# A change to a kernel

A Trainium2 kernel in raw Bass for eight cores. Each change is traced through the code before it is run; then its result is given, and at the end why.

## The inputs

From the reference program:

~~~python
kernel_name = 'mk_seq_postln_d1_jaxref_1024_cbb286'
def setup_inputs(seed: int = 0):
    np.random.seed(seed)
    _w = jnp.asarray
    def _L0_attn_setup():
        import jax, jax.numpy as jnp
        import numpy as np
        D_IN, W_POS = (1024, 128)
        POS2_, POS3_, SCR4_ = (144, 272, 403)
        B, S = (4, 4096)
        def _make_params():
            w_q = np.zeros((W_POS + 1, D_IN), dtype=np.float32)
            b_q = -np.ones(W_POS + 1, dtype=np.float32)
            for k in range(W_POS):
                w_q[k, POS3_ + k] = 2.0
            b_q[W_POS] = 1.0
            w_k = np.zeros((W_POS + 1, D_IN), dtype=np.float32)
            b_k = -np.ones(W_POS + 1, dtype=np.float32)
            for k in range(W_POS):
                w_k[k, POS2_ + k] = 2.0
            b_k[W_POS] = 0.0
            w_v = np.zeros((D_IN, D_IN), dtype=np.float32)
            b_v = np.zeros(D_IN, dtype=np.float32)
            b_v[SCR4_] = 1.0
            k_0 = np.zeros(W_POS + 1, dtype=np.float32)
            k_0[W_POS] = float(W_POS - 1)
            v_0 = np.zeros(D_IN, dtype=np.float32)
            return {k: jnp.asarray(v) for k, v in dict(w_q=w_q, b_q=b_q, w_k=w_k, b_k=b_k, w_v=w_v, b_v=b_v, k_0=k_0, v_0=v_0).items()}
        key = jax.random.key(seed)
        inp = {'x': jax.random.normal(key, (B, S, D_IN), dtype=jnp.float32)}
        inp.update(_make_params())
        return inp
    _L0_attn_in = _L0_attn_setup()
    def _L0_ffn_setup():
        import jax, jax.numpy as jnp
        import numpy as np
        ALPHA = 1.0
        key = jax.random.key(seed)
        ks = jax.random.split(key, 7)
        B, S, IN, OUT = (8, 8192, 1024, 1024)
        RANK, DDIM, UDIM = (4, 100, 50)
        return {'hidden_states': jax.random.normal(ks[0], (B, S, IN), dtype=jnp.float32), 'W': jax.random.normal(ks[1], (OUT, IN), dtype=jnp.float32) * 0.02, 'b': jax.random.normal(ks[2], (OUT,), dtype=jnp.float32) * 0.02, 'lora_down': jax.random.normal(ks[3], (RANK, DDIM), dtype=jnp.float32) * 0.1, 'lora_up': jax.random.normal(ks[4], (UDIM, RANK), dtype=jnp.float32) * 0.1, 'down_aux': jax.random.normal(ks[5], (DDIM, IN), dtype=jnp.float32) * 0.03, 'up_aux': jax.random.normal(ks[6], (OUT, UDIM), dtype=jnp.float32) * 0.03}
    _L0_ffn_in = _L0_ffn_setup()
    _d = {
        "L0_attn_x": _L0_attn_in["x"],
        "L0_attn_w_q": _L0_attn_in["w_q"],
        "L0_attn_b_q": _L0_attn_in["b_q"],
        "L0_attn_w_k": _L0_attn_in["w_k"],
        "L0_attn_b_k": _L0_attn_in["b_k"],
        "L0_attn_w_v": _L0_attn_in["w_v"],
        "L0_attn_b_v": _L0_attn_in["b_v"],
        "L0_attn_k_0": _L0_attn_in["k_0"],
        "L0_attn_v_0": _L0_attn_in["v_0"],
        "L0_ffn_W": _L0_ffn_in["W"],
        "L0_ffn_b": _L0_ffn_in["b"],
        "L0_ffn_lora_down": _L0_ffn_in["lora_down"],
        "L0_ffn_lora_up": _L0_ffn_in["lora_up"],
        "L0_ffn_down_aux": _L0_ffn_in["down_aux"],
        "L0_ffn_up_aux": _L0_ffn_in["up_aux"],
    }
    _x0 = _d["L0_attn_x"]
    _d["L0_attn_x"] = jax.random.normal(jax.random.fold_in(jax.random.key(seed), 1), (8, 2048, 1024), dtype=_x0.dtype)
    del _x0
    return _d
~~~

## The kernel

This version passes the check below. Parts that the changes do not touch are left out, as marked.

~~~python
import numpy as np
import concourse.bass as bass
import concourse.mybir as mybir
from concourse.bass_utils import run_bass_kernel_spmd
F32 = mybir.dt.float32
BF16 = mybir.dt.bfloat16
AX = mybir.AxisListType.X
OP = mybir.AluOpType
AF = mybir.ActivationFunctionType
S = 2048
D = 1024
NT = 16
ND = 8
EPS = 1e-5
WQ = 288
NS = 8
NWARM = 18
NFILL = 4
VU = ([(t, 0) for t in range(8)] + [(t, 1) for t in range(8)]
      + [(t, n) for t in range(8, NT) for n in range(2)])
VBANK = [u % 8 for u in range(16)] + [4 + u % 4 for u in range(16)]
VPREV = [max([p for p in range(u) if VBANK[p] == VBANK[u]], default=-1) for u in range(32)]
def build_nc():
    nc = bass.Bass("TRN2", target_bir_lowering=False)
    x_d = nc.dram_tensor("x", [S, D], F32, kind="ExternalInput")
    xP_d = nc.dram_tensor("xP", [16, 128, 1024], F32, kind="ExternalInput")
    wqkP_d = nc.dram_tensor("wqkP", [2, 128, 4 * WQ], F32, kind="ExternalInput")
    bcols_d = nc.dram_tensor("bcols", [128, 3], F32, kind="ExternalInput")
    wvP_d = nc.dram_tensor("wvP", [8, 128, 1024], F32, kind="ExternalInput")
    bvb_d = nc.dram_tensor("bvb", [128, D], F32, kind="ExternalInput")
    k0m_d = nc.dram_tensor("k0m", [128, 32], F32, kind="ExternalInput")
    k0e_d = nc.dram_tensor("k0e", [128, 164], F32, kind="ExternalInput")
    v0b_d = nc.dram_tensor("v0b", [128, D], F32, kind="ExternalInput")
    bb_d = nc.dram_tensor("bb", [128, D], F32, kind="ExternalInput")
    WT_d = nc.dram_tensor("WT", [D, D], F32, kind="ExternalInput")
    da_d = nc.dram_tensor("da", [100, D], F32, kind="ExternalInput")
    uaT_d = nc.dram_tensor("uaT", [50, D], F32, kind="ExternalInput")
    ldT_d = nc.dram_tensor("ldT", [100, 32], F32, kind="ExternalInput")
    lu_d = nc.dram_tensor("lu", [50, 32], F32, kind="ExternalInput")
    out_d = nc.dram_tensor("out", [S, D], F32, kind="ExternalOutput")
    sink_d = nc.dram_tensor("sink", [4, 512], F32, kind="Internal")
    top = [16512]
    def at(name, cols, dt, off):
        return nc.alloc_sbuf_tensor_at(name, [128, cols], dt, offset=off)
    def region(nbytes):
        off = top[0]
        top[0] += (nbytes + 31) // 32 * 32
        return off
    XT = at("XT", ND * S, BF16, region(ND * S * 2))
    WV = at("WV", ND * D, BF16, region(ND * D * 2))
    WQK = at("WQK", ND * WQ, BF16, region(ND * WQ * 2))
    o_stg = region(49152)
    STG = [at(f"stg{i}", 1024, F32, o_stg + i * 4096) for i in range(12)]
    PT = [at(f"pt{i}", S, BF16, o_stg + i * 4096) for i in range(4)]
    RING = [at(f"ring{i}", D, F32, o_stg + 16384 + i * 4096) for i in range(NS)]
    VH = at("VH", NT * D, BF16, region(NT * D * 2))
    QT = at("QT", S, BF16, region(S * 2))
    KT = at("KT", S, BF16, region(S * 2))
    KB = at("KB", S, BF16, region(S * 2))
    KE = at("KE", 512, BF16, region(1024))
    P = [at(f"p{i}", S, BF16, region(S * 2)) for i in range(2)]
    o_we = region(ND * D * 2)
    WEFF = at("WEFF", ND * D, BF16, o_we)
    WQS = at("WQS", ND * WQ, F32, o_we)
# ... lines 65 to 67 left out
    DAB = at("DAB", D, BF16, o_x1t)
    UAB = at("UAB", D, BF16, o_x1t + D * 2)
    BVB = at("BVB", D, F32, region(D * 4))
    V0B = at("V0B", D, F32, region(D * 4))
    BB = at("BB", D, F32, region(D * 4))
    VT = at("VT", D, F32, region(D * 4))
    AB = at("AB", D, BF16, region(D * 2))
    UB = at("UB", 512, BF16, region(1024))
    LDB = at("LDB", 32, BF16, region(64))
    LUB = at("LUB", 32, BF16, region(64))
    SK = at("SK", 512, F32, region(2048))
    WZ = at("WZ", 512, BF16, region(1024))
    K0M = at("K0M", 32, BF16, region(64))
    K0E = at("K0E", 164, BF16, region(352))
    QC = at("QC", 16, F32, region(64))
    BCOL = at("BCOL", 3, F32, region(32))
    EPSC = at("EPSC", 1, F32, region(32))
    M2 = at("M2", 32, F32, region(128))
    NM = at("NM", 16, F32, region(64))
    PS = at("PS", 16, F32, region(64))
    LACC = at("LACC", 16, F32, region(64))
    LS = at("LS", 16, F32, region(64))
    RLH = at("RLH", 16, F32, region(64))
    ST = at("ST", 24, F32, region(96))
    SQ = at("SQ", D, BF16, region(D * 2))
    SY = at("SY", 32, F32, region(128))
    SZ = at("SZ", 32, F32, region(128))
# ... lines 95 to 106 left out
    PB = nc.alloc_psum_tensor("PB", [128, 4096], F32)
    def bank(b, n=1):
        return PB[:, b * 512:(b + n) * 512]
    sem = nc.alloc_semaphore
    q_wqk = [sem(f"q_wqk{i}") for i in range(2)]
    q_xp = [sem(f"q_xp{i}") for i in range(16)]
    q_wv = [sem(f"q_wv{i}") for i in range(8)]
    q_bcol, q_bvb, q_v0b, q_bb, q_k0, q_srow, q_sk = (
        sem(n) for n in ("q_bcol", "q_bvb", "q_v0b", "q_bb", "q_k0", "q_srow", "q_sk"))
    t_kb, t_qc, v_kb, v_qc = (sem(n) for n in ("t_kb", "t_qc", "v_kb", "v_qc"))
    a_sq1, a_sq2, v_sy, v_sz = (sem(n) for n in ("a_sq1", "a_sq2", "v_sy", "v_sz"))
    q_lora, q_w = sem("q_lora"), sem("q_w")
# ... lines 119 to 121 left out
    q_out = [sem(f"q_out{i}") for i in range(NS)]
    t_qk, t_e2, t_sink, t_v, t_s = (sem(n) for n in ("t_qk", "t_e2", "t_sink", "t_v", "t_s"))
    t_lora, t_ct, t_pv, t_ffn = (sem(n) for n in ("t_lora", "t_ct", "t_pv", "t_ffn"))
    v_init, v_xp, v_wv, v_v, v_nm = (
        sem(n) for n in ("v_init", "v_xp", "v_wv", "v_v", "v_nm"))
    v_rl, v_y, v_weff, v_z, v_ag2 = (
        sem(n) for n in ("v_rl", "v_y", "v_weff", "v_z", "v_ag2"))
    a_wqk, a_wv, a_xp, a_qk, a_e2, a_sk, a_exp, a_ps = (
        sem(n) for n in ("a_wqk", "a_wv", "a_xp", "a_qk", "a_e2", "a_sk", "a_exp", "a_ps"))
    a_lora, a_ln1, a_r1, a_n1, a_x1b, a_ln2, a_r2, a_n2, a_out = (
        sem(n) for n in ("a_lora", "a_ln1", "a_r1", "a_n1", "a_x1b", "a_ln2", "a_r2", "a_n2",
                         "a_out"))
    v_mn1, v_mn2, v_out = (sem(n) for n in ("v_mn1", "v_mn2", "v_out"))
    g_dv, g_xb, g_vt, g_xs, g_x1, g_yb = (sem(n) for n in ("g_dv", "g_xb", "g_vt", "g_xs", "g_x1", "g_yb"))
    with nc.Block() as blk:
        @blk.sync
        def _(sy):
            def load_x(k, slot):
                sy.dma_start(STG[slot][:, :], xP_d[k, :, :]).then_inc(q_xp[k], 16)
            def load_wv(k, slot):
                sy.dma_start(STG[slot][:, :], wvP_d[k, :, :]).then_inc(q_wv[k], 16)
# ... lines 143 to 169 left out
            def store(k):
                sy.wait_ge(a_out, k + 1)
                sy.dma_start(out_d[k * 128:(k + 1) * 128, :],
                             RING[k % NS][:, :]).then_inc(q_out[k % NS], 16)
# ... lines 174 to 199 left out
        def _(te):
            def warm(n):
                for _ in range(n):
                    te.matmul(bank(7), WZ[:, 0:128], WZ[:, :], start=True, stop=True)
            def qk(sc):
                bq, bk = (2, 3) if sc % 2 == 1 else (0, 1)
                if sc == 0:
                    te.wait_ge(a_wqk, 2)
                    te.wait_ge(v_v, 10)
                elif sc == 1:
                    te.wait_ge(v_v, 12)
                elif sc == 2:
                    te.wait_ge(a_qk, 2)
                else:
                    te.wait_ge(v_xp, 8)
                    te.wait_ge(a_qk, 4)
                for c in range(ND):
                    rhs = XT[:, c * S + sc * 512:c * S + (sc + 1) * 512]
                    iq = te.matmul(bank(bq), WQK[:, c * WQ:c * WQ + 128], rhs,
                                   start=(c == 0), stop=(c == ND - 1))
                    ik = te.matmul(bank(bk), WQK[:, c * WQ + 128:c * WQ + 256], rhs,
                                   start=(c == 0), stop=(c == ND - 1))
                iq.then_inc(t_qk, 1)
                ik.then_inc(t_qk, 1)
            def vmm(u, c):
                t, n = VU[u]
                return te.matmul(bank(VBANK[u]),
                                 XT[:, c * S + t * 128:c * S + (t + 1) * 128],
                                 WV[:, c * D + n * 512:c * D + (n + 1) * 512],
                                 start=(c == 0), stop=(c == ND - 1))
            def vblocks(us, p):
                if p < 3:
                    for c in (2 * p, 2 * p + 1):
                        for u in us:
                            vmm(u, c)
                else:
                    for u in us:
                        vmm(u, 6)
                        vmm(u, 7).then_inc(t_v, 1)
            def vfirst():
                for p in range(4):
                    te.wait_ge(a_xp, p + 1)
                    te.wait_ge(v_wv, p + 1)
                    vblocks(range(0, 4), p)
                    if p < 3:
                        warm(NFILL)
                for p in range(4):
                    te.wait_ge(v_xp, p + 1)
                    vblocks(range(4, 8), p)
                for p in range(4):
                    te.wait_ge(a_wv, p + 1)
                    if p == 0:
                        for c in (0, 1):
                            for u in range(8, 12):
                                if c == 0:
                                    te.wait_ge(v_v, u - 7)
                                vmm(u, c)
                        for c in (0, 1):
                            for u in range(12, 16):
                                if c == 0:
                                    te.wait_ge(v_v, u - 7)
                                vmm(u, c)
                    else:
                        vblocks(range(8, 16), p)
            def vunit(u):
                te.wait_ge(v_v, VPREV[u] + 1)
                for c in range(ND):
                    ins = vmm(u, c)
                ins.then_inc(t_v, 1)
            def e2():
                te.wait_ge(a_xp, 8)
                te.wait_ge(v_xp, 8)
                te.wait_ge(v_v, 13)
                for c in range(ND):
                    for n in range(4):
                        ins = te.matmul(PB[32 * n:32 * n + 32, 2048:2560],
                                        WQK[:, c * WQ + 256:c * WQ + 288],
                                        XT[:, c * S + n * 512:c * S + (n + 1) * 512],
                                        start=(c == 0), stop=(c == ND - 1),
                                        tile_position=(0, 32 * n))
                ins.then_inc(t_e2, 1)
            def k_spread():
                te.wait_ge(a_e2, 1)
                te.wait_ge(q_k0, 32)
                te.wait_ge(v_v, 16)
                for n in range(4):
                    ins = te.matmul(bank(4 + n), K0E[32 * n:32 * n + 2, 32:160],
                                    KE[32 * n:32 * n + 2, :], start=True, stop=True,
                                    tile_position=(32 * n, 0))
                ins.then_inc(t_kb, 1)
            def q_columns():
                te.wait_ge(a_qk, 6)
                for m in range(4):
                    ins = te.matmul(bank(0)[:, 4 * m:4 * m + 4], KE[:, m * 128:(m + 1) * 128],
                                    K0E[:, 160:164], start=True, stop=True)
                ins.then_inc(t_qc, 1)
            def sinks():
                te.wait_ge(v_qc, 1)
                te.wait_ge(a_qk, 8)
                for n in range(4):
                    te.matmul(PB[32 * n:32 * n + 32, 512:1024], K0M[:, :],
                              QT[:, n * 512:(n + 1) * 512], start=True, stop=False,
                              tile_position=(0, 32 * n))
                for n in range(4):
                    ins = te.matmul(PB[32 * n:32 * n + 32, 512:1024], K0E[32 * n:32 * n + 2, 0:32],
                                    KE[32 * n:32 * n + 2, :], start=False, stop=True,
                                    tile_position=(32 * n, 32 * n))
                ins.then_inc(t_sink, 1)
            def lora():
                te.wait_ge(a_sk, 1)
                te.wait_ge(q_lora, 64)
                for h in range(2):
                    for n in range(2):
                        te.matmul(PB[32 * n:32 * n + 32, h * 512:(h + 1) * 512], LDB[0:100, :],
                                  DAB[0:100, h * 512:(h + 1) * 512], start=True, stop=True,
                                  tile_position=(0, 32 * n))
                for n in range(2):
                    ins = te.matmul(PB[32 * n:32 * n + 32, 1024:1536], LUB[0:50, :],
                                    UAB[0:50, n * 512:(n + 1) * 512], start=True, stop=True,
                                    tile_position=(0, 32 * n))
                ins.then_inc(t_lora, 1)
            def scores(j):
                te.wait_ge(a_exp, j) if j >= 1 else te.wait_ge(v_weff, 4)
                for n in range(4):
                    ins = te.matmul(bank(n), QT[:, j * 128:(j + 1) * 128],
                                    KT[:, n * 512:(n + 1) * 512], start=True, stop=True)
                ins.then_inc(t_s, 1)
            def ct(c):
                if c == 0:
                    te.wait_ge(a_lora, 1)
                elif 2 <= c < 4:
                    te.wait_ge(v_weff, c - 1)
                elif c == 4:
                    te.wait_ge(v_v, 32)
                elif c > 4:
                    te.wait_ge(v_weff, c)
                b = 2 * (c % 2) if c < 4 else 6
                for n in range(2):
                    ins = te.matmul(bank(b + n), AB[32 * n:32 * n + 4, c * 128:(c + 1) * 128],
                                    UB[32 * n:32 * n + 4, :], start=True, stop=True,
                                    tile_position=(32 * n, 0))
                ins.then_inc(t_ct, 1)
            def pv(i, n):
                if n == 0:
                    te.wait_ge(q_pt[i % 2], 16 * (i // 2 + 1))
                te.wait_ge(v_y, 2 * (i - 1) + n + 1) if i >= 1 else te.wait_ge(v_v, 31 + n)
                for c in range(NT):
                    ins = te.matmul(bank(4 + n), PT[i % 4][:, c * 128:(c + 1) * 128],
                                    VH[:, c * D + n * 512:c * D + (n + 1) * 512],
                                    start=(c == 0), stop=(c == NT - 1))
                ins.then_inc(t_pv, 1)
            def ffn(i, n):
                if n == 0:
                    te.wait_ge(q_x1t[i % 2], 16 * (i // 2 + 1))
                if i == 0:
                    te.wait_ge(v_weff, ND)
                else:
                    te.wait_ge(v_z, 2 * (i - 1) + n + 1)
                for c in range(ND):
                    ins = te.matmul(bank(6 + n), X1T[i % 4][:, c * 128:(c + 1) * 128],
                                    WEFF[:, c * D + n * 512:c * D + (n + 1) * 512],
                                    start=(c == 0), stop=(c == ND - 1))
                ins.then_inc(t_ffn, 1)
            def ffn_end():
                i = NT - 1
                te.wait_ge(v_y, 2 * i + 1)
                for q, dst in ((2, bank(7)[:, 0:256]), (3, bank(4)[:, 0:256])):
                    if q == 2:
                        te.wait_ge(v_z, 2 * (i - 1) + 2)
                    for c in range(ND):
                        ins = te.matmul(dst, X1T[i % 4][:, c * 128:(c + 1) * 128],
                                        WEFF[:, c * D + q * 256:c * D + (q + 1) * 256],
                                        start=(c == 0), stop=(c == ND - 1))
                    ins.then_inc(t_ffn, 1)
            te.wait_ge(v_init, 1)
            warm(NWARM)
            vfirst()
            qk(0)
            qk(1)
            e2()
            qk(2)
            k_spread()
            qk(3)
            q_columns()
            te.wait_ge(v_kb, 1)
            vunit(16)
            sinks()
            for u in range(17, 21):
                vunit(u)
            lora()
            vunit(21)
            ct(0)
            ct(1)
            vunit(22)
            ct(2)
            vunit(23)
            ct(3)
            vunit(24)
            scores(0)
            for u in range(25, 29):
                vunit(u)
            scores(1)
            for u in range(29, 32):
                vunit(u)
            for i in range(NT):
                if i + 2 < NT:
                    scores(i + 2)
                pv(i, 0)
                if i < 2:
                    ct(4 + 2 * i)
                pv(i, 1)
                if i < 2:
                    ct(5 + 2 * i)
                elif i < NT - 2:
                    ffn(i - 2, 0)
                    ffn(i - 2, 1)
            for i in range(NT - 4, NT - 1):
# ... lines 417 to 421 left out
        def _(ve):
            ve.memset(WZ[:, :], 0.0).then_inc(v_init, 1)
            ve.memset(EPSC[:, :], EPS / 4).then_inc(v_init, 1)
            def cast_wv(k):
# ... lines 426 to 431 left out
            def cast_x(k, slot):
                sc, p = divmod(k, 4)
                ve.wait_ge(q_xp[k], 16)
                ve.tensor_copy(
                    XT[:, :].rearrange("p (c w) -> p c w",
                                       c=ND)[:, 2 * p:2 * p + 2, sc * 512:(sc + 1) * 512],
                    STG[slot][:, :].rearrange("p (c w) -> p c w", c=2)).then_inc(v_xp, 1)
            def vevac(u):
                t, n = VU[u]
                ve.wait_ge(t_v, u + 1)
                ve.tensor_copy(VH[:, t * D + n * 512:t * D + (n + 1) * 512],
                               bank(VBANK[u])).then_inc(v_v, 1)
            def smax(j):
                ve.wait_ge(t_s, j + 1)
                ve.scalar_tensor_tensor(bank(0, 4), KB[:, :], QC[:, j:j + 1], bank(0, 4),
                                        OP.mult, OP.add)
                ve.drain()
                ve.reduce_max(M2[:, 2 * j:2 * j + 1], bank(0, 4), axis=AX)
                ve.drain()
                if j == 0:
                    ve.wait_ge(q_sk, 16)
                ve.tensor_reduce(NM[:, j:j + 1], M2[:, 2 * j:2 * j + 2], axis=AX, op=OP.max,
                                 negate=True).then_inc(v_nm, 1)
            def row_sum(j):
                ve.wait_ge(a_ps, j + 1)
                ve.tensor_scalar(LS[:, j:j + 1], LACC[:, j:j + 1], PS[:, j:j + 1], 2.0,
                                 OP.add, OP.mult)
                ve.drain()
                ve.reciprocal(RLH[:, j:j + 1], LS[:, j:j + 1]).then_inc(v_rl, 1)
            def y_half(i, n):
                sl = slice(n * 512, (n + 1) * 512)
                ve.wait_ge(t_pv, 2 * i + n + 1)
                if n == 0:
                    ve.wait_ge(g_xs, i + 1)
                ve.scalar_tensor_tensor(RING[i % NS][:, sl], bank(4 + n), RLH[:, i:i + 1],
                                        RING[i % NS][:, sl], OP.mult, OP.add,
                                        accum_out=SY[:, 2 * i + n:2 * i + n + 1]
                                        ).then_inc(v_y, 1)
            def mean1(i):
                ve.wait_ge(v_y, 2 * i + 2)
                ve.tensor_scalar(MN1[:, i:i + 1], SY[:, 2 * i:2 * i + 1],
                                 SY[:, 2 * i + 1:2 * i + 2], -1.0 / D,
                                 OP.add, OP.mult).then_inc(v_mn1, 1)
            def weff(c):
                ve.wait_ge(t_ct, c + 1)
                if c == 0:
                    ve.wait_ge(q_w, 128)
                ve.tensor_tensor(WEFF[:, c * D:(c + 1) * D],
                                 bank(2 * (c % 2) if c < 4 else 6, 2),
                                 WEFF[:, c * D:(c + 1) * D], OP.add).then_inc(v_weff, 1)
            def z_half(i, n):
                sl = slice(n * 512, (n + 1) * 512)
                ve.wait_ge(t_ffn, 2 * i + n + 1)
                if n == 0:
                    ve.wait_ge(g_yb, i + 1)
                ve.scalar_tensor_tensor(RING[i % NS][:, sl], bank(6 + n), 1.0,
                                        RING[i % NS][:, sl], OP.mult, OP.add,
                                        accum_out=SZ[:, 2 * i + n:2 * i + n + 1]
                                        ).then_inc(v_z, 1)
            def mean2(i):
                ve.wait_ge(v_z, 2 * i + 2)
                ve.tensor_scalar(MN2[:, i:i + 1], SZ[:, 2 * i:2 * i + 1],
                                 SZ[:, 2 * i + 1:2 * i + 2], -1.0 / D,
                                 OP.add, OP.mult).then_inc(v_mn2, 1)
            def z_end():
# ... lines 497 to 512 left out
                ve.tensor_scalar(RING[i % NS][:, 512:1024], RING[i % NS][:, 512:1024],
                                 MV2[:, 0:1], R2[:, i:i + 1],
                                 OP.subtract, OP.mult).then_inc(v_out, 1)
            for p in range(4):
                cast_wv(p)
# ... lines 518 to 521 left out
                vevac(u)
            for p in range(4):
                cast_x(12 + p, 8 + p)
            ve.wait_ge(t_kb, 1)
            ve.tensor_copy(KB[:, :], bank(4, 4)).then_inc(v_kb, 1)
            ve.wait_ge(t_qc, 1)
            ve.tensor_copy(QC[:, :].rearrange("p (n m) -> p m n", n=4),
                           bank(0)[:, 0:16].rearrange("p (m n) -> p m n", m=4)).then_inc(v_qc, 1)
            for u in range(16, 22):
                vevac(u)
            weff(0)
            weff(1)
            vevac(22)
            weff(2)
            vevac(23)
            weff(3)
            vevac(24)
            ve.wait_ge(v_qc, 1)
            smax(0)
            vevac(25)
            vevac(26)
            row_sum(0)
            vevac(27)
            vevac(28)
            smax(1)
            for u in range(29, 32):
                vevac(u)
            row_sum(1)
            for i in range(NT):
                if i + 2 < NT:
                    smax(i + 2)
                y_half(i, 0)
                if i < 2:
                    weff(4 + 2 * i)
                y_half(i, 1)
                mean1(i)
                if i + 2 < NT:
                    row_sum(i + 2)
                if i < 2:
                    weff(5 + 2 * i)
                elif i < NT - 2:
                    z_half(i - 2, 0)
                    z_half(i - 2, 1)
                    mean2(i - 2)
# ... lines 566 to 571 left out
        def _(ac):
            ac.preload_act_table_set("natural_log_exp_and_others")
            def cast_wqk(h):
                ac.wait_ge(q_wqk[h], 16)
                ac.activation(WQK[:, 4 * h * WQ:4 * (h + 1) * WQ],
                              WQS[:, 4 * h * WQ:4 * (h + 1) * WQ], AF.Copy).then_inc(a_wqk, 1)
# ... lines 578 to 584 left out
            def cast_x(k, slot):
                sc, p = divmod(k, 4)
                ac.wait_ge(q_xp[k], 16)
                ac.activation(
                    XT[:, :].rearrange("p (c w) -> p c w",
                                       c=ND)[:, 2 * p:2 * p + 2, sc * 512:(sc + 1) * 512],
                    STG[slot][:, :].rearrange("p (c w) -> p c w", c=2),
                    AF.Copy).then_inc(a_xp, 1)
            def qk_evac(sc):
                bq, bk = (2, 3) if sc % 2 == 1 else (0, 1)
                if sc == 0:
                    ac.wait_ge(q_bcol, 16)
                ac.wait_ge(t_qk, 2 * sc + 2)
                ac.activation(QT[:, sc * 512:(sc + 1) * 512], bank(bq), AF.Identity,
                              bias=BCOL[:, 0:1], scale=1.0).then_inc(a_qk, 1)
                ac.activation(KT[:, sc * 512:(sc + 1) * 512], bank(bk), AF.Identity,
                              bias=BCOL[:, 1:2], scale=1.0).then_inc(a_qk, 1)
            def pexp(j):
                ac.wait_ge(v_nm, j + 1)
                if j >= 2:
                    ac.wait_ge(q_pt[j % 2], 16 * (j // 2))
                ac.activation(P[j % 2][:, :], bank(0, 4), AF.Exp, bias=NM[:, j:j + 1], scale=1.0,
                              accum_out=LACC[:, j:j + 1]).then_inc(a_exp, 1)
                ac.activation(PS[:, j:j + 1], M2[:, 2 * j + 1:2 * j + 2], AF.Exp,
                              bias=NM[:, j:j + 1], scale=1.0).then_inc(a_ps, 1)
            def rstd1(i):
                ac.wait_ge(v_mn1, i + 1)
# ... lines 612 to 625 left out
            def x1b(i):
                ac.wait_ge(a_n1, i + 1)
                ac.activation(X1B[i % 2][:, :], RING[i % NS][:, :], AF.Identity,
                              bias=NM1[:, i:i + 1], scale=R1[:, i:i + 1]).then_inc(a_x1b, 1)
# ... lines 630 to 649 left out
            def norm2(i):
                ac.wait_ge(a_n2, i + 1)
                w = D if i < NT - 1 else 512
                ac.activation(RING[i % NS][:, 0:w], RING[i % NS][:, 0:w], AF.Identity,
                              bias=NM2[:, i:i + 1], scale=R2[:, i:i + 1]).then_inc(a_out, 1)
# ... lines 655 to 662 left out
            for sc in range(2):
                qk_evac(sc)
            ac.wait_ge(t_e2, 1)
            ac.activation(KE[:, :], bank(4), AF.Identity,
                          bias=BCOL[:, 2:3], scale=1.0).then_inc(a_e2, 1)
            for sc in range(2, 4):
                qk_evac(sc)
            ac.wait_ge(t_sink, 1)
            ac.activation(SK[:, :], bank(1), AF.Copy).then_inc(a_sk, 1)
            ac.wait_ge(a_sk, 1)
            ac.dma_start(sink_d[:, :], SK[0:128:32, :]).then_inc(q_srow, 16)
            ac.wait_ge(t_lora, 1)
            ac.activation(AB[0:64, :], PB[0:64, 0:1024], AF.Copy)
            ac.activation(UB[0:64, :], PB[0:64, 1024:1536], AF.Copy).then_inc(a_lora, 1)
            ac.wait_ge(q_srow, 16)
            ac.dma_start(M2[:, :].rearrange("p (j k) -> p j k", k=2)[:, :, 1],
                         sink_d.rearrange("n (j p) -> p (n j)", p=128),
                         allow_slow_non_contiguous=True).then_inc(q_sk, 16)
            pexp(0)
            pexp(1)
            ac.wait_ge(v_init, 2)
            for i in range(NT):
                if 3 <= i < NT - 1:
                    rstd2(i - 3)
# ... lines 687 to 698 left out
        def _(g):
            g.wait_ge(a_wqk, 2)
            g.wait_ge(v_xp, 8)
            g.wait_ge(a_xp, 8)
            g.dma_start(K0M[:, :], k0m_d[:, :]).then_inc(q_k0, 16)
            g.dma_start(K0E[:, :], k0e_d[:, :]).then_inc(q_k0, 16)
            g.dma_start(DAB[0:100, :], da_d[:, :]).then_inc(q_lora, 16)
            g.dma_start(UAB[0:50, :], uaT_d[:, :]).then_inc(q_lora, 16)
            g.dma_start(LDB[0:100, :], ldT_d[:, :]).then_inc(q_lora, 16)
            g.dma_start(LUB[0:50, :], lu_d[:, :]).then_inc(q_lora, 16)
            for c in range(ND):
                g.dma_start(WEFF[:, c * D:(c + 1) * D],
                            WT_d[c * 128:(c + 1) * 128, :]).then_inc(q_w, 16)
            g.wait_ge(q_sk, 16)
            for i in range(NS):
                g.dma_start(RING[i][:, :], x_d[i * 128:(i + 1) * 128, :]).then_inc(q_x[i], 16)
            def add_bv(i):
                g.wait_ge(q_x[i], 16)
                g.tensor_tensor(RING[i % NS][:, :], RING[i % NS][:, :], BVB[:, :],
                                OP.add).then_inc(g_xb, 1)
            def add_sink(i):
                add_bv(i)
# ... lines 721 to 751 left out
_NC_CACHE = {}
def pieces(a, blocks):
    v = a.reshape(blocks, 512, 4, 2, 128).transpose(0, 2, 4, 3, 1)
    return np.ascontiguousarray(v.reshape(blocks * 4, 128, 1024))
def kernel(**inp):
# ... lines 757 to 763 left out
    k0 = np.asarray(inp["L0_attn_k_0"], dtype=np.float32)
    v0 = np.asarray(inp["L0_attn_v_0"], dtype=np.float32)
    W = np.asarray(inp["L0_ffn_W"], dtype=np.float32)
# ... lines 767 to 773 left out
    wqkT[:, 128:256] = wk[:128].T
    wqkT[:, 256] = wk[128]
    wqkT[:, 257] = wq[128]
    bcols = np.zeros((128, 3), dtype=np.float32)
    bcols[:, 0] = bq[:128]
    bcols[:, 1] = bk[:128]
    bcols[0::32, 2] = bk[128]
    bcols[1::32, 2] = bq[128]
    k0m = np.zeros((128, 32), dtype=np.float32)
    k0m[:, 0] = k0[:128]
    k0e = np.zeros((128, 164), dtype=np.float32)
    k0e[1::32, 0] = k0[128]
    k0e[0::32, 32:160] = 1.0
    for n in range(4):
        k0e[32 * n + 1, 160 + n] = 1.0
    ldT = np.zeros((100, 32), dtype=np.float32)
    ldT[:, 0:4] = ld.T
    luT = np.zeros((50, 32), dtype=np.float32)
    luT[:, 0:4] = lu
    common = dict(
        wqkP=np.ascontiguousarray(
            wqkT.reshape(2, 4, 128, WQ).transpose(0, 2, 1, 3).reshape(2, 128, 4 * WQ)),
        bcols=bcols,
        wvP=pieces(wv, 2),
        bvb=np.ascontiguousarray(np.tile(bv[None, :], (128, 1))),
        k0m=k0m,
        k0e=k0e,
        v0b=np.ascontiguousarray(np.tile(v0[None, :], (128, 1))),
        bb=np.ascontiguousarray(np.tile(b[None, :], (128, 1))),
        WT=np.ascontiguousarray(W.T),
# ... lines 804 to 812 left out
    for core in range(8):
# ... lines 814 to 821 left out
~~~

## The check

Each version is built for the chip and then run in the instruction-level simulator with its race detector on. The run must end, and the outputs must be finite and agree with the reference within bounds. A version can fail by a data race, a semaphore race, a deadlock, NaN or inf, wrong values, a read of memory that it has not written, or a refusal by the build. The simulator fills memory that was never written with NaN and refuses most reads of bytes that still belong to an earlier tile.

## Change 1, to the kernel above

~~~diff
--- before.py
+++ after.py
@@ -18,18 +18,20 @@
 NFILL = 4
 VU = ([(t, 0) for t in range(8)] + [(t, 1) for t in range(8)]
       + [(t, n) for t in range(8, NT) for n in range(2)])
-VBANK = [u % 8 for u in range(16)] + [4 + u % 4 for u in range(16)]
+VBANK = [u % 8 for u in range(16)] + [4] + [4 + u % 4 for u in range(15)]
+VACT = (18, 19, 22, 23, 24, 25, 26, 27, 30, 31)
+VDONE = [sum((w in VACT) == (u in VACT) for w in range(u + 1)) for u in range(32)]
 VPREV = [max([p for p in range(u) if VBANK[p] == VBANK[u]], default=-1) for u in range(32)]
 def build_nc():
     nc = bass.Bass("TRN2", target_bir_lowering=False)
     x_d = nc.dram_tensor("x", [S, D], F32, kind="ExternalInput")
     xP_d = nc.dram_tensor("xP", [16, 128, 1024], F32, kind="ExternalInput")
     wqkP_d = nc.dram_tensor("wqkP", [2, 128, 4 * WQ], F32, kind="ExternalInput")
-    bcols_d = nc.dram_tensor("bcols", [128, 3], F32, kind="ExternalInput")
+    bcols_d = nc.dram_tensor("bcols", [128, 4], F32, kind="ExternalInput")
     wvP_d = nc.dram_tensor("wvP", [8, 128, 1024], F32, kind="ExternalInput")
     bvb_d = nc.dram_tensor("bvb", [128, D], F32, kind="ExternalInput")
-    k0m_d = nc.dram_tensor("k0m", [128, 32], F32, kind="ExternalInput")
-    k0e_d = nc.dram_tensor("k0e", [128, 164], F32, kind="ExternalInput")
+    k0m_d = nc.dram_tensor("k0m", [128, 2], F32, kind="ExternalInput")
+    pick_d = nc.dram_tensor("pick", [128, 132], F32, kind="ExternalInput")
     v0b_d = nc.dram_tensor("v0b", [128, D], F32, kind="ExternalInput")
     bb_d = nc.dram_tensor("bb", [128, D], F32, kind="ExternalInput")
     WT_d = nc.dram_tensor("WT", [D, D], F32, kind="ExternalInput")
@@ -38,7 +40,6 @@
     ldT_d = nc.dram_tensor("ldT", [100, 32], F32, kind="ExternalInput")
     lu_d = nc.dram_tensor("lu", [50, 32], F32, kind="ExternalInput")
     out_d = nc.dram_tensor("out", [S, D], F32, kind="ExternalOutput")
-    sink_d = nc.dram_tensor("sink", [4, 512], F32, kind="Internal")
     top = [16512]
     def at(name, cols, dt, off):
         return nc.alloc_sbuf_tensor_at(name, [128, cols], dt, offset=off)
@@ -75,12 +76,11 @@
     UB = at("UB", 512, BF16, region(1024))
     LDB = at("LDB", 32, BF16, region(64))
     LUB = at("LUB", 32, BF16, region(64))
-    SK = at("SK", 512, F32, region(2048))
     WZ = at("WZ", 512, BF16, region(1024))
-    K0M = at("K0M", 32, BF16, region(64))
-    K0E = at("K0E", 164, BF16, region(352))
+    K0M = at("K0M", 2, BF16, region(32))
+    PICK = at("PICK", 132, BF16, region(288))
     QC = at("QC", 16, F32, region(64))
-    BCOL = at("BCOL", 3, F32, region(32))
+    BCOL = at("BCOL", 4, F32, region(32))
     EPSC = at("EPSC", 1, F32, region(32))
     M2 = at("M2", 32, F32, region(128))
     NM = at("NM", 16, F32, region(64))
@@ -111,8 +111,8 @@
     q_wqk = [sem(f"q_wqk{i}") for i in range(2)]
     q_xp = [sem(f"q_xp{i}") for i in range(16)]
     q_wv = [sem(f"q_wv{i}") for i in range(8)]
-    q_bcol, q_bvb, q_v0b, q_bb, q_k0, q_srow, q_sk = (
-        sem(n) for n in ("q_bcol", "q_bvb", "q_v0b", "q_bb", "q_k0", "q_srow", "q_sk"))
+    q_bcol, q_bvb, q_v0b, q_bb, q_k0 = (
+        sem(n) for n in ("q_bcol", "q_bvb", "q_v0b", "q_bb", "q_k0"))
     t_kb, t_qc, v_kb, v_qc = (sem(n) for n in ("t_kb", "t_qc", "v_kb", "v_qc"))
     a_sq1, a_sq2, v_sy, v_sz = (sem(n) for n in ("a_sq1", "a_sq2", "v_sy", "v_sz"))
     q_lora, q_w = sem("q_lora"), sem("q_w")
@@ -122,12 +122,12 @@
     q_out = [sem(f"q_out{i}") for i in range(NS)]
     t_qk, t_e2, t_sink, t_v, t_s = (sem(n) for n in ("t_qk", "t_e2", "t_sink", "t_v", "t_s"))
     t_lora, t_ct, t_pv, t_ffn = (sem(n) for n in ("t_lora", "t_ct", "t_pv", "t_ffn"))
-    v_init, v_xp, v_wv, v_v, v_nm = (
-        sem(n) for n in ("v_init", "v_xp", "v_wv", "v_v", "v_nm"))
+    v_init, v_xp, v_wv, v_v, v_nm, v_sk, a_v = (
+        sem(n) for n in ("v_init", "v_xp", "v_wv", "v_v", "v_nm", "v_sk", "a_v"))
     v_rl, v_y, v_weff, v_z, v_ag2 = (
         sem(n) for n in ("v_rl", "v_y", "v_weff", "v_z", "v_ag2"))
-    a_wqk, a_wv, a_xp, a_qk, a_e2, a_sk, a_exp, a_ps = (
-        sem(n) for n in ("a_wqk", "a_wv", "a_xp", "a_qk", "a_e2", "a_sk", "a_exp", "a_ps"))
+    a_wqk, a_wv, a_xp, a_qk, a_e2, a_exp, a_ps = (
+        sem(n) for n in ("a_wqk", "a_wv", "a_xp", "a_qk", "a_e2", "a_exp", "a_ps"))
     a_lora, a_ln1, a_r1, a_n1, a_x1b, a_ln2, a_r2, a_n2, a_out = (
         sem(n) for n in ("a_lora", "a_ln1", "a_r1", "a_n1", "a_x1b", "a_ln2", "a_r2", "a_n2",
                          "a_out"))
@@ -261,18 +261,20 @@
                                 vmm(u, c)
                     else:
                         vblocks(range(8, 16), p)
+            def v_moved(u):
+                te.wait_ge(a_v if u in VACT else v_v, VDONE[u])
             def vunit(u):
-                te.wait_ge(v_v, VPREV[u] + 1)
+                v_moved(VPREV[u])
                 for c in range(ND):
                     ins = vmm(u, c)
                 ins.then_inc(t_v, 1)
             def e2():
                 te.wait_ge(a_xp, 8)
                 te.wait_ge(v_xp, 8)
-                te.wait_ge(v_v, 13)
+                te.wait_ge(v_v, 14)
                 for c in range(ND):
                     for n in range(4):
-                        ins = te.matmul(PB[32 * n:32 * n + 32, 2048:2560],
+                        ins = te.matmul(PB[32 * n:32 * n + 32, 2560:3072],
                                         WQK[:, c * WQ + 256:c * WQ + 288],
                                         XT[:, c * S + n * 512:c * S + (n + 1) * 512],
                                         start=(c == 0), stop=(c == ND - 1),
@@ -281,9 +283,9 @@
             def k_spread():
                 te.wait_ge(a_e2, 1)
                 te.wait_ge(q_k0, 32)
-                te.wait_ge(v_v, 16)
+                te.wait_ge(v_v, 17)
                 for n in range(4):
-                    ins = te.matmul(bank(4 + n), K0E[32 * n:32 * n + 2, 32:160],
+                    ins = te.matmul(bank(4 + n), PICK[32 * n:32 * n + 2, 4:132],
                                     KE[32 * n:32 * n + 2, :], start=True, stop=True,
                                     tile_position=(32 * n, 0))
                 ins.then_inc(t_kb, 1)
@@ -291,58 +293,68 @@
                 te.wait_ge(a_qk, 6)
                 for m in range(4):
                     ins = te.matmul(bank(0)[:, 4 * m:4 * m + 4], KE[:, m * 128:(m + 1) * 128],
-                                    K0E[:, 160:164], start=True, stop=True)
+                                    PICK[:, 0:4], start=True, stop=True)
                 ins.then_inc(t_qc, 1)
             def sinks():
-                te.wait_ge(v_qc, 1)
+                te.wait_ge(a_lora, 1)
                 te.wait_ge(a_qk, 8)
-                for n in range(4):
-                    te.matmul(PB[32 * n:32 * n + 32, 512:1024], K0M[:, :],
-                              QT[:, n * 512:(n + 1) * 512], start=True, stop=False,
-                              tile_position=(0, 32 * n))
-                for n in range(4):
-                    ins = te.matmul(PB[32 * n:32 * n + 32, 512:1024], K0E[32 * n:32 * n + 2, 0:32],
-                                    KE[32 * n:32 * n + 2, :], start=False, stop=True,
-                                    tile_position=(32 * n, 32 * n))
+                for j in range(NT):
+                    ins = te.matmul(bank(7)[:, j:j + 1], QT[:, j * 128:(j + 1) * 128],
+                                    K0M[:, 0:1], start=True, stop=True)
                 ins.then_inc(t_sink, 1)
             def lora():
-                te.wait_ge(a_sk, 1)
+                te.wait_ge(v_kb, 1)
                 te.wait_ge(q_lora, 64)
                 for h in range(2):
-                    for n in range(2):
-                        te.matmul(PB[32 * n:32 * n + 32, h * 512:(h + 1) * 512], LDB[0:100, :],
-                                  DAB[0:100, h * 512:(h + 1) * 512], start=True, stop=True,
-                                  tile_position=(0, 32 * n))
-                for n in range(2):
-                    ins = te.matmul(PB[32 * n:32 * n + 32, 1024:1536], LUB[0:50, :],
-                                    UAB[0:50, n * 512:(n + 1) * 512], start=True, stop=True,
-                                    tile_position=(0, 32 * n))
+                    for n in range(4):
+                        te.matmul(PB[32 * n:32 * n + 32, 2560 + h * 512:3072 + h * 512],
+                                  LDB[0:100, :], DAB[0:100, h * 512:(h + 1) * 512],
+                                  start=True, stop=True, tile_position=(0, 32 * n))
+                for n in range(4):
+                    ins = te.matmul(PB[32 * n:32 * n + 32, 3584:4096], LUB[0:50, :],
+                                    UAB[0:50, (n % 2) * 512:(n % 2 + 1) * 512],
+                                    start=True, stop=True, tile_position=(0, 32 * n))
                 ins.then_inc(t_lora, 1)
             def scores(j):
-                te.wait_ge(a_exp, j) if j >= 1 else te.wait_ge(v_weff, 4)
+                if j == 0:
+                    te.wait_ge(v_qc, 1)
+                else:
+                    te.wait_ge(a_exp, j)
+                if j in (1, 2):
+                    te.wait_ge(v_weff, 2 + 2 * j)
                 for n in range(4):
                     ins = te.matmul(bank(n), QT[:, j * 128:(j + 1) * 128],
                                     KT[:, n * 512:(n + 1) * 512], start=True, stop=True)
                 ins.then_inc(t_s, 1)
+            def ct_pair(p):
+                te.wait_ge(a_exp, 2 if p == 2 else 1)
+                if p == 1:
+                    te.wait_ge(v_weff, 2)
+                for g in range(4):
+                    c = 2 * p + g // 2
+                    ins = te.matmul(bank(g), AB[32 * g:32 * g + 4, c * 128:(c + 1) * 128],
+                                    UB[32 * g:32 * g + 4, :], start=True, stop=True,
+                                    tile_position=(32 * g, 0))
+                ins.then_inc(t_ct, 1)
             def ct(c):
-                if c == 0:
-                    te.wait_ge(a_lora, 1)
-                elif 2 <= c < 4:
-                    te.wait_ge(v_weff, c - 1)
-                elif c == 4:
-                    te.wait_ge(v_v, 32)
-                elif c > 4:
-                    te.wait_ge(v_weff, c)
-                b = 2 * (c % 2) if c < 4 else 6
+                if c == 6:
+                    v_moved(31)
+                    v_moved(28)
+                else:
+                    te.wait_ge(v_weff, 7)
                 for n in range(2):
-                    ins = te.matmul(bank(b + n), AB[32 * n:32 * n + 4, c * 128:(c + 1) * 128],
+                    ins = te.matmul(bank(6 + n), AB[32 * n:32 * n + 4, c * 128:(c + 1) * 128],
                                     UB[32 * n:32 * n + 4, :], start=True, stop=True,
                                     tile_position=(32 * n, 0))
                 ins.then_inc(t_ct, 1)
             def pv(i, n):
                 if n == 0:
                     te.wait_ge(q_pt[i % 2], 16 * (i // 2 + 1))
-                te.wait_ge(v_y, 2 * (i - 1) + n + 1) if i >= 1 else te.wait_ge(v_v, 31 + n)
+                if i >= 1:
+                    te.wait_ge(v_y, 2 * (i - 1) + n + 1)
+                else:
+                    v_moved(29)
+                    v_moved(31)
                 for c in range(NT):
                     ins = te.matmul(bank(4 + n), PT[i % 4][:, c * 128:(c + 1) * 128],
                                     VH[:, c * D + n * 512:c * D + (n + 1) * 512],
@@ -376,41 +388,38 @@
             vfirst()
             qk(0)
             qk(1)
+            vunit(16)
             e2()
             qk(2)
             k_spread()
             qk(3)
             q_columns()
-            te.wait_ge(v_kb, 1)
-            vunit(16)
+            lora()
+            vunit(17)
             sinks()
-            for u in range(17, 21):
+            scores(0)
+            for u in range(18, 22):
                 vunit(u)
-            lora()
-            vunit(21)
-            ct(0)
-            ct(1)
+            ct_pair(0)
             vunit(22)
-            ct(2)
             vunit(23)
-            ct(3)
+            ct_pair(1)
             vunit(24)
-            scores(0)
-            for u in range(25, 29):
+            vunit(25)
+            scores(1)
+            for u in range(26, 30):
                 vunit(u)
-            scores(1)
-            for u in range(29, 32):
-                vunit(u)
+            ct_pair(2)
+            vunit(30)
+            vunit(31)
             for i in range(NT):
                 if i + 2 < NT:
                     scores(i + 2)
                 pv(i, 0)
                 if i < 2:
-                    ct(4 + 2 * i)
+                    ct(6 + i)
                 pv(i, 1)
-                if i < 2:
-                    ct(5 + 2 * i)
-                elif i < NT - 2:
+                if 2 <= i < NT - 2:
                     ffn(i - 2, 0)
                     ffn(i - 2, 1)
             for i in range(NT - 4, NT - 1):
@@ -449,7 +458,7 @@
                 ve.reduce_max(M2[:, 2 * j:2 * j + 1], bank(0, 4), axis=AX)
                 ve.drain()
                 if j == 0:
-                    ve.wait_ge(q_sk, 16)
+                    ve.wait_ge(v_sk, 1)
                 ve.tensor_reduce(NM[:, j:j + 1], M2[:, 2 * j:2 * j + 2], axis=AX, op=OP.max,
                                  negate=True).then_inc(v_nm, 1)
             def row_sum(j):
@@ -473,11 +482,11 @@
                                  SY[:, 2 * i + 1:2 * i + 2], -1.0 / D,
                                  OP.add, OP.mult).then_inc(v_mn1, 1)
             def weff(c):
-                ve.wait_ge(t_ct, c + 1)
+                ve.wait_ge(t_ct, c // 2 + 1 if c < 6 else c - 2)
                 if c == 0:
                     ve.wait_ge(q_w, 128)
                 ve.tensor_tensor(WEFF[:, c * D:(c + 1) * D],
-                                 bank(2 * (c % 2) if c < 4 else 6, 2),
+                                 bank(2 * (c % 2) if c < 6 else 6, 2),
                                  WEFF[:, c * D:(c + 1) * D], OP.add).then_inc(v_weff, 1)
             def z_half(i, n):
                 sl = slice(n * 512, (n + 1) * 512)
@@ -522,44 +531,42 @@
                 vevac(u)
             for p in range(4):
                 cast_x(12 + p, 8 + p)
+            vevac(16)
             ve.wait_ge(t_kb, 1)
             ve.tensor_copy(KB[:, :], bank(4, 4)).then_inc(v_kb, 1)
             ve.wait_ge(t_qc, 1)
             ve.tensor_copy(QC[:, :].rearrange("p (n m) -> p m n", n=4),
                            bank(0)[:, 0:16].rearrange("p (m n) -> p m n", m=4)).then_inc(v_qc, 1)
-            for u in range(16, 22):
-                vevac(u)
-            weff(0)
-            weff(1)
-            vevac(22)
-            weff(2)
-            vevac(23)
-            weff(3)
-            vevac(24)
+            vevac(17)
             ve.wait_ge(v_qc, 1)
+            ve.wait_ge(t_sink, 1)
+            ve.wait_ge(q_bcol, 16)
+            ve.scalar_tensor_tensor(M2[:, :].rearrange("p (j k) -> p j k", k=2)[:, :, 1],
+                                    QC[:, :], BCOL[:, 3:4], bank(7)[:, 0:16],
+                                    OP.mult, OP.add).then_inc(v_sk, 1)
             smax(0)
-            vevac(25)
-            vevac(26)
+            vevac(20)
+            vevac(21)
             row_sum(0)
-            vevac(27)
+            for c in range(4):
+                weff(c)
+            smax(1)
             vevac(28)
-            smax(1)
-            for u in range(29, 32):
-                vevac(u)
+            vevac(29)
             row_sum(1)
+            weff(4)
+            weff(5)
             for i in range(NT):
                 if i + 2 < NT:
                     smax(i + 2)
                 y_half(i, 0)
                 if i < 2:
-                    weff(4 + 2 * i)
+                    weff(6 + i)
                 y_half(i, 1)
                 mean1(i)
                 if i + 2 < NT:
                     row_sum(i + 2)
-                if i < 2:
-                    weff(5 + 2 * i)
-                elif i < NT - 2:
+                if 2 <= i < NT - 2:
                     z_half(i - 2, 0)
                     z_half(i - 2, 1)
                     mean2(i - 2)
@@ -599,6 +606,11 @@
                               bias=BCOL[:, 0:1], scale=1.0).then_inc(a_qk, 1)
                 ac.activation(KT[:, sc * 512:(sc + 1) * 512], bank(bk), AF.Identity,
                               bias=BCOL[:, 1:2], scale=1.0).then_inc(a_qk, 1)
+            def vmove(u):
+                t, n = VU[u]
+                ac.wait_ge(t_v, u + 1)
+                ac.activation(VH[:, t * D + n * 512:t * D + (n + 1) * 512], bank(VBANK[u]),
+                              AF.Copy).then_inc(a_v, 1)
             def pexp(j):
                 ac.wait_ge(v_nm, j + 1)
                 if j >= 2:
@@ -663,23 +675,21 @@
             for sc in range(2):
                 qk_evac(sc)
             ac.wait_ge(t_e2, 1)
-            ac.activation(KE[:, :], bank(4), AF.Identity,
+            ac.activation(KE[:, :], bank(5), AF.Identity,
                           bias=BCOL[:, 2:3], scale=1.0).then_inc(a_e2, 1)
             for sc in range(2, 4):
                 qk_evac(sc)
-            ac.wait_ge(t_sink, 1)
-            ac.activation(SK[:, :], bank(1), AF.Copy).then_inc(a_sk, 1)
-            ac.wait_ge(a_sk, 1)
-            ac.dma_start(sink_d[:, :], SK[0:128:32, :]).then_inc(q_srow, 16)
             ac.wait_ge(t_lora, 1)
-            ac.activation(AB[0:64, :], PB[0:64, 0:1024], AF.Copy)
-            ac.activation(UB[0:64, :], PB[0:64, 1024:1536], AF.Copy).then_inc(a_lora, 1)
-            ac.wait_ge(q_srow, 16)
-            ac.dma_start(M2[:, :].rearrange("p (j k) -> p j k", k=2)[:, :, 1],
-                         sink_d.rearrange("n (j p) -> p (n j)", p=128),
-                         allow_slow_non_contiguous=True).then_inc(q_sk, 16)
+            ac.activation(AB[:, :], PB[:, 2560:3584], AF.Copy)
+            ac.activation(UB[:, :], PB[:, 3584:4096], AF.Copy).then_inc(a_lora, 1)
+            vmove(18)
+            vmove(19)
             pexp(0)
+            for u in range(22, 28):
+                vmove(u)
             pexp(1)
+            vmove(30)
+            vmove(31)
             ac.wait_ge(v_init, 2)
             for i in range(NT):
                 if 3 <= i < NT - 1:
@@ -701,7 +711,7 @@
             g.wait_ge(v_xp, 8)
             g.wait_ge(a_xp, 8)
             g.dma_start(K0M[:, :], k0m_d[:, :]).then_inc(q_k0, 16)
-            g.dma_start(K0E[:, :], k0e_d[:, :]).then_inc(q_k0, 16)
+            g.dma_start(PICK[:, :], pick_d[:, :]).then_inc(q_k0, 16)
             g.dma_start(DAB[0:100, :], da_d[:, :]).then_inc(q_lora, 16)
             g.dma_start(UAB[0:50, :], uaT_d[:, :]).then_inc(q_lora, 16)
             g.dma_start(LDB[0:100, :], ldT_d[:, :]).then_inc(q_lora, 16)
@@ -709,7 +719,6 @@
             for c in range(ND):
                 g.dma_start(WEFF[:, c * D:(c + 1) * D],
                             WT_d[c * 128:(c + 1) * 128, :]).then_inc(q_w, 16)
-            g.wait_ge(q_sk, 16)
             for i in range(NS):
                 g.dma_start(RING[i][:, :], x_d[i * 128:(i + 1) * 128, :]).then_inc(q_x[i], 16)
             def add_bv(i):
@@ -774,18 +783,18 @@
     wqkT[:, 128:256] = wk[:128].T
     wqkT[:, 256] = wk[128]
     wqkT[:, 257] = wq[128]
-    bcols = np.zeros((128, 3), dtype=np.float32)
+    bcols = np.zeros((128, 4), dtype=np.float32)
     bcols[:, 0] = bq[:128]
     bcols[:, 1] = bk[:128]
     bcols[0::32, 2] = bk[128]
     bcols[1::32, 2] = bq[128]
-    k0m = np.zeros((128, 32), dtype=np.float32)
+    bcols[:, 3] = k0[128]
+    k0m = np.zeros((128, 2), dtype=np.float32)
     k0m[:, 0] = k0[:128]
-    k0e = np.zeros((128, 164), dtype=np.float32)
-    k0e[1::32, 0] = k0[128]
-    k0e[0::32, 32:160] = 1.0
+    pick = np.zeros((128, 132), dtype=np.float32)
     for n in range(4):
-        k0e[32 * n + 1, 160 + n] = 1.0
+        pick[32 * n + 1, n] = 1.0
+    pick[0::32, 4:132] = 1.0
     ldT = np.zeros((100, 32), dtype=np.float32)
     ldT[:, 0:4] = ld.T
     luT = np.zeros((50, 32), dtype=np.float32)
@@ -797,7 +806,7 @@
         wvP=pieces(wv, 2),
         bvb=np.ascontiguousarray(np.tile(bv[None, :], (128, 1))),
         k0m=k0m,
-        k0e=k0e,
+        pick=pick,
         v0b=np.ascontiguousarray(np.tile(v0[None, :], (128, 1))),
         bb=np.ascontiguousarray(np.tile(b[None, :], (128, 1))),
         WT=np.ascontiguousarray(W.T),
~~~

### Trace

1. The hunks in order.
 - Constants: `VBANK` for u=16..31 is shifted, and `VACT` and `VDONE` are new. `bcols` grows to 4 columns, `k0m` shrinks to 2, `pick` replaces `k0e`, and `sink_d` goes.
 - SBUF: `SK` and `K0E` go; `PICK` (288 bytes) and a 4-column `BCOL` come.
 - Semaphores: `q_srow`, `q_sk` and `a_sk` go; `v_sk` and `a_v` come.
 - TensorE: `v_moved`, `vunit`, `e2` (bank 4 to 5), `k_spread`, `q_columns`, `sinks` (bank 7, columns 0..15), `lora` (banks 5, 6, 7, four quadrants), `scores`, new `ct_pair` (banks 0..3), `ct` for 6 and 7, `pv`, and the main order.
 - VectorE: `smax` waits `v_sk`, `weff` has new counts, one new `scalar_tensor_tensor` writes `M2`, and the order changes.
 - ScalarE: `vmove` is added, `KE` comes from bank 5, `AB` and `UB` cover all partitions, and the sink DMAs go.
 - GpSimd: loads `PICK` and drops `q_sk`. Host: `bcols[:, 3]`, `k0m`, `pick`.

2. Tables by hand. `VBANK`: 16→4, 17→4, 18→5, 19→6, 20→7, 21→4, 22→5, 23→6, 24→7, 25→4, 26→5, 27→6, 28→7, 29→4, 30→5, 31→6. `VPREV`: 16→12, 17→16, 18→13, 19→14, 20→15, 21→17, 22→18, 24→20, 28→24, 31→27. `VDONE`, VectorE side: u=12→13, 13→14, 15→16, 16→17, 17→18, 20→19, 21→20, 28→21, 29→22. ScalarE side: 18→1, 19→2, 22..27→3..8, 30→9, 31→10. VectorE issues `vevac` for 16, 17, 20, 21, 28, 29 in that order, and ScalarE issues `vmove` for 18, 19, 22..27, 30, 31. Both orders agree with the counts.

3. Is there a cycle early on? `vunit(16)` waits v_v 13 and `e2` waits 14, which frees bank 5 from u=13. `k_spread` waits v_v 17, met by `vevac(16)`, which follows the x casts. `q_columns` waits a_qk 6; `lora` waits v_kb 1, met after `k_spread`. `sinks` waits a_lora 1, met after t_lora, and a_qk 8. No loop appears.

4. Later order. `pexp(0)` needs v_nm 1 from `smax(0)`, which needs t_s 1. `scores(0)` precedes `vunit(18)` and needs only v_qc. `ct_pair(0)` needs a_exp 1, `ct_pair(1)` needs v_weff 2, and `scores(1)` needs a_exp 1 and v_weff 4. VectorE runs `weff` 0..3 before `smax(1)`, which fits. ScalarE moves 22..27 before `pexp(1)`; `vunit(26)` needs a_v 3 and `vunit(27)` a_v 4, both moved already. `ct_pair(2)` waits a_exp 2, reached after `smax(1)`. `scores(2)` waits v_weff 6, and `weff(4)` and `weff(5)` need t_ct 3, already issued. The chain advances.

5. Does `weff` read the right data? In `ct_pair`, g=0,1 give c=2p into banks 0 and 1; g=2,3 give c=2p+1 into banks 2 and 3. `UB[32*g...]` holds half `n % 2`, equal to g % 2. `weff` for c<6 reads `bank(2 * (c % 2), 2)` on t_ct c//2+1. For c=6 it waits 4 and for c=7 it waits 5: five increments in all. The arithmetic matches. Row tiles write four different banks, so no two of them share a bank.

6. New operands. `M2[..., 1]` is [128,16], as are `QC` and `bank(7)[:, 0:16]`. There is one PSUM tensor input, and the Trainium skill's PSUM page limits VectorE to one. `BCOL[:, 3:4]` is guarded by `q_bcol` 16 and `QC` by `v_qc`. Values: column j is score j against k0, plus the last q row times k0[128], which replaces the old sink row. `K0M` and `PICK` are covered by q_k0 32 in `k_spread`, ahead of `q_columns` and `sinks` on the same queue.

7. Bank reuse after `k_spread`. It writes banks 4..7, and VectorE copies them to `KB` (v_kb). `lora` waits v_kb, so banks 5..7 are free then; `vunit(17)` follows on the same queue, so bank 4 is free too. `sinks` writes bank 7 after a_lora, when `UB` has been read from it. `vunit(18)` and `vunit(19)` write banks 5 and 6, and the earlier a_lora wait also covers `AB`. These are ordered.

8. Bank 7 after `sinks`: who reads it, and does the next writer wait? The reader is `ve.scalar_tensor_tensor(M2..., bank(7)[:, 0:16], ...).then_inc(v_sk, 1)`. The next TensorE write to bank 7 is `vunit(20)`, since VBANK[20] = 7. Its wait is `v_moved(VPREV[20])` = `v_moved(15)`, so `te.wait_ge(v_v, 16)`. That count was reached before `k_spread`, which itself waited for 17.

9. Could another wait on TensorE between `sinks` and `vunit(20)` cover the read? `scores(0)` waits v_qc 1, incremented by the `QC` copy, which precedes the M2 instruction on VectorE. `vunit(18)` waits v_v 14 and `vunit(19)` waits v_v 15, both old. `scores(0)` has j=0, so it takes neither a_exp nor v_weff. `vunit(21)` waits v_v 18, but it is after `vunit(20)`, and `vevac(17)` is ahead of the M2 instruction anyway. `v_sk` is waited for only in `smax(0)`, on VectorE. So no path leads from the completed M2 read to `vunit(20)`.

10. Is the overlap real? `vunit(20)` with c=0 uses `start=True` and writes all 512 columns of bank 7 on 128 partitions, including columns 0..15, which still hold the sink scores. VectorE may still be at `vevac(17)` while TensorE runs `scores(0)`, `vunit(18)` and `vunit(19)`. Usual timing leaves room for the read to finish first, but only by duration. The PSUM page asks for a semaphore guard by bank × quadrant; the hardware does not arbitrate. This is an unordered write after read.

11. Remaining places. `vunit(24)` on bank 7 waits v_v 19 (u=20) and `vunit(28)` waits a_v 5 (u=24). `pv(0)` waits v_v 22 and a_v 10, covering every VH block. `ct(6)` covers banks 6 and 7 with 31 and 28. `ct_pair(0)` after a_exp 1 overwrites banks 0..3, already read by `pexp(0)`.

12. Dropping `q_sk` on GpSimd: RING overlays STG slots 4..11. Waits v_xp 8 and a_xp 8 remain. VectorE's wv casts precede its last x casts. ScalarE's order of wv casts and x casts is in left-out lines, so ring loads against those slots stay undecided here. Left out in whole or part: add_bias, add_sink, cast_wv, kernel, p_transpose, rstd1, rstd2, x1_transpose, z_end; none lies between `sinks` and `vunit(20)` on TensorE.

13. Weighing: no deadlock, shape fault or value fault was found in the printed lines. The one firm fault is the missing order between the M2 read of bank 7 and the `vunit(20)` write. The waits are absent on every schedule, so a race detector that follows semaphores should report it even where timing is kind. The forecast is a data race on PSUM bank 7.

Verdict before the run: it fails with a data race (chance of passing: 6 in 100).

### Result

The version failed with a data race.

~~~text
RaceCondition: Single-core race (core 0)
READ(XT_43) without proper synchronization with prior op WRITE(XT_43) which is Activation instruction #11, but this READ is only synchronized with Activation instructions through #10.
Prior Instruction I-2291 : ACT Activation out=[dt.bfloat16@XT_43_set+1024:[[16384, 128], [2048, 2], [1, 512]]] in=[dt.float32@stg4_50_set:[[1024, 128], [1, 1024]], 0, 1, 0] func=ActivationFunctionType.Copy  update:S[a_xp]++1
Current Instruction I-532 :  PE Matmult out=[dt.float32@PB_set+2048:[[4096, 128], [1, 512]]] in=[dt.bfloat16@WV_44_set:[[8192, 128], [1, 512]], dt.bfloat16@XT_43_set+1024:[[16384, 128], [1, 128]]] start_tensor_calc=True stop_tensor_calc=False tile_size=(128, 128) tile_position=(0, 0) 
~~~

## Trying a fix

The PE matmul reads XT at element 1024 and writes PB at 2048, bank 4: `vmm(16, 0)`, with VU[16] = (8, 0). The Activation cast writes XT from 1024, so sc=2, p=0, with a_xp. Ten casts likely precede it: a_wqk 2, a_xp 4, a_wv 4. TensorE has waited only for those; count 5 of a_xp is uncovered. The change moved `vunit(16)` ahead of `e2()`, whose a_xp 8 wait had covered all four sc=2 casts. The unit reads all eight chunks of t=8, so a_xp 8 belongs before its first matmul; e2 keeps its wait. Later units follow it. A separate missing order, named in steps 8 to 10, remains on bank 7: `vunit(20)` must wait v_sk 1.

~~~diff
--- before.py
+++ after.py
@@ -265,4 +265,8 @@
                 te.wait_ge(a_v if u in VACT else v_v, VDONE[u])
             def vunit(u):
+                if u == 16:
+                    te.wait_ge(a_xp, 8)
+                if u == 20:
+                    te.wait_ge(v_sk, 1)
                 v_moved(VPREV[u])
                 for c in range(ND):
~~~

The a_xp wait covers the XT casts, and e2 already waited there for the same count with nothing issued in between except `vunit(16)`, so it should add no cycle. v_sk needs only t_sink, `vevac(17)` and earlier loads, all issued before `vunit(20)`. The remaining risk is the removed q_sk wait before the RING loads, whose slot history is partly left out, and values from the new sink column. Chance of passing: 84 in 100.

The patched version passed the check.

The run confirms that the patched version passes. It did not test the two waits apart, so the `v_sk` one is not proven by it, and nothing ran on a chip. The ScalarE cast order that the try counts on is in left-out lines; the message's #10 and #11 agree with it. The patch cures the fault. Chunks 0 and 1 need only `a_xp` 5, so waits inside the c loop could ask for less at first.

## Why change 1 failed

A wait that frees a PSUM bank need not cover the operands: `v_moved(VPREV[16])` waits for `v_v` 13, which guards bank 4 and not the sc=2 columns of `XT`. Before the change, queue order behind `e2()` supplied that guard. The Trainium skill, page "Trainium Architecture — The Big Picture", gives the rule: engines run in parallel and only semaphores order them. On a chip the matmul may read `XT` columns not yet cast (not run).

The trace in hindsight. The outcome was reached by a wrong cause: the reported race is on `XT`, not on PSUM bank 7. Step 3 decided it by omission: it followed `v_v` for `vunit(16)` and did not ask which `XT` columns that unit reads.

Step 13 is false: "The one firm fault is the missing order between the M2 read of bank 7 and the `vunit(20)` write." A second stands earlier, on columns 1024..1151 of each `XT` chunk.

The bank 7 finding of steps 8 to 10 recounts correctly. The patched version closes it with `te.wait_ge(v_sk, 1)`; no run printed reports that pair.

Step 12 left the ring loads open over left-out lines. The patched version, which also lacks `q_sk`, settles that for the simulator.

To carry over. When a change moves a matmul ahead of another block on the same queue, list the waits inside the block it jumped over and check each operand it reads (here `XT` behind `a_xp` 8), not just the bank it writes.
